# Ordering of the last unit's output phase on the Vector engine against output stores still reading the shared image buffer

A Trainium2 kernel in raw Bass, reviewed for correctness before it was run.

## The reference

~~~python
import numpy as np
import jax
import jax.numpy as jnp
def _softmax(x, axis=-1):
    return jax.nn.softmax(x, axis=axis)
def _gelu(x):
    return jax.nn.gelu(x, approximate=True)
def _silu(x):
    return jax.nn.silu(x)
def _sigmoid(x):
    return jax.nn.sigmoid(x)
def _layernorm(x, axis=-1, eps=1e-5):
    m = jnp.mean(x, axis=axis, keepdims=True)
    v = jnp.var(x, axis=axis, keepdims=True)
    return (x - m) / jnp.sqrt(v + eps)
def _scatter_add(tgt, idx, src, axis=0):
    return tgt.at[idx].add(src)
def _segment_sum(src, seg, n):
    return jax.ops.segment_sum(src, seg, n)
kernel_name = 'mk_conv_seq_d1_conv_nhwc768_943412'
def setup_inputs(seed: int = 0):
    np.random.seed(seed)
    _w = jnp.asarray
    def _rec_inputs():
        import jax
        import jax.numpy as jnp
        _gk = jax.random.key(seed)
        x = -4.65e-05 + 0.9999 * jax.random.normal(jax.random.fold_in(_gk, 1), (2, 128, 256, 768), jnp.float32)
        return x
    x = _rec_inputs()
    def _L0_conv_setup():
        import jax, jax.numpy as jnp
        import numpy as np
        DIM = 768
        N_BLOCKS = 8
        BLOCK = DIM // N_BLOCKS
        HIDDEN = BLOCK * 1
        LAMBDA = 0.01
        def _softshrink(x, lam):
            return jnp.sign(x) * jnp.maximum(jnp.abs(x) - lam, 0.0)
        key = jax.random.key(seed)
        ks = jax.random.split(key, 5)
        B, H, W = (2, 128, 256)
        x = jax.random.normal(ks[0], (B, H, W, DIM), dtype=jnp.float32)
        std = 0.02
        w1r = std * jax.random.truncated_normal(ks[1], -2.0, 2.0, (N_BLOCKS, BLOCK, HIDDEN), jnp.float32)
        w1i = std * jax.random.truncated_normal(ks[2], -2.0, 2.0, (N_BLOCKS, BLOCK, HIDDEN), jnp.float32)
        w2r = std * jax.random.truncated_normal(ks[3], -2.0, 2.0, (N_BLOCKS, HIDDEN, BLOCK), jnp.float32)
        w2i = std * jax.random.truncated_normal(ks[4], -2.0, 2.0, (N_BLOCKS, HIDDEN, BLOCK), jnp.float32)
        b1r = jnp.zeros((N_BLOCKS, HIDDEN), jnp.float32)
        b1i = jnp.zeros((N_BLOCKS, HIDDEN), jnp.float32)
        b2r = jnp.zeros((N_BLOCKS, BLOCK), jnp.float32)
        b2i = jnp.zeros((N_BLOCKS, BLOCK), jnp.float32)
        return {'x': x, 'w1r': w1r, 'w1i': w1i, 'b1r': b1r, 'b1i': b1i, 'w2r': w2r, 'w2i': w2i, 'b2r': b2r, 'b2i': b2i}
    _L0_conv_all = _L0_conv_setup()
    _L0_conv_in = {k: v for k, v in _L0_conv_all.items() if k in ('w1r', 'w1i', 'b1r', 'b1i', 'w2r', 'w2i', 'b2r', 'b2i', )}
    del _L0_conv_all
    return {
        "x": x,
        "L0_conv_w1r": _L0_conv_in["w1r"],
        "L0_conv_w1i": _L0_conv_in["w1i"],
        "L0_conv_b1r": _L0_conv_in["b1r"],
        "L0_conv_b1i": _L0_conv_in["b1i"],
        "L0_conv_w2r": _L0_conv_in["w2r"],
        "L0_conv_w2i": _L0_conv_in["w2i"],
        "L0_conv_b2r": _L0_conv_in["b2r"],
        "L0_conv_b2i": _L0_conv_in["b2i"],
    }
def reference(x, L0_conv_w1r, L0_conv_w1i, L0_conv_b1r, L0_conv_b1i, L0_conv_w2r, L0_conv_w2i, L0_conv_b2r, L0_conv_b2i):
    import jax
    import jax.numpy as jnp
    def _L0_conv_ref(x, w1r, w1i, b1r, b1i, w2r, w2i, b2r, b2i):
        import jax, jax.numpy as jnp
        import numpy as np
        DIM = 768
        N_BLOCKS = 8
        BLOCK = DIM // N_BLOCKS
        HIDDEN = BLOCK * 1
        LAMBDA = 0.01
        def _softshrink(x, lam):
            return jnp.sign(x) * jnp.maximum(jnp.abs(x) - lam, 0.0)
        B, H, W, D = x.shape
        residual = x
        xf = jnp.fft.rfft2(x, axes=(1, 2), norm='ortho')
        xf = xf.reshape(B, H, W // 2 + 1, N_BLOCKS, BLOCK)
        xr, xi = (jnp.real(xf), jnp.imag(xf))
        o1r = jnp.einsum('bhwns,nse->bhwne', xr, w1r) - jnp.einsum('bhwns,nse->bhwne', xi, w1i) + b1r
        o1i = jnp.einsum('bhwns,nse->bhwne', xr, w1i) + jnp.einsum('bhwns,nse->bhwne', xi, w1r) + b1i
        o1r = jax.nn.relu(o1r)
        o1i = jax.nn.relu(o1i)
        o2r = jnp.einsum('bhwne,nes->bhwns', o1r, w2r) - jnp.einsum('bhwne,nes->bhwns', o1i, w2i) + b2r
        o2i = jnp.einsum('bhwne,nes->bhwns', o1r, w2i) + jnp.einsum('bhwne,nes->bhwns', o1i, w2r) + b2i
        o2r = _softshrink(o2r, LAMBDA)
        o2i = _softshrink(o2i, LAMBDA)
        xc = (o2r + 1j * o2i).reshape(B, H, W // 2 + 1, D)
        out = jnp.fft.irfft2(xc, s=(H, W), axes=(1, 2), norm='ortho')
        return out + residual
    def _gn(v, G=32, eps=1e-5):
        B_, H_, W_, C_ = v.shape
        g = v.reshape(B_, H_, W_, G, C_ // G)
        m = jnp.mean(g, axis=(1, 2, 4), keepdims=True)
        s = jnp.var(g, axis=(1, 2, 4), keepdims=True)
        return ((g - m) / jnp.sqrt(s + eps)).reshape(v.shape)
    def _ln_c(v, eps=1e-6):
        m = jnp.mean(v, axis=-1, keepdims=True)
        s = jnp.var(v, axis=-1, keepdims=True)
        return (v - m) / jnp.sqrt(s + eps)
    def _ln_t(v, eps=1e-5):
        m = jnp.mean(v, axis=-1, keepdims=True)
        s = jnp.var(v, axis=-1, keepdims=True)
        return (v - m) / jnp.sqrt(s + eps)
    def _to_tokens(v):
        B_, H_, W_, C_ = v.shape
        return v.reshape(B_, H_ * W_, C_)
    def _from_tokens(t, like):
        return t.reshape(like.shape)
    x = _L0_conv_ref(x, L0_conv_w1r, L0_conv_w1i, L0_conv_b1r, L0_conv_b1i, L0_conv_w2r, L0_conv_w2i, L0_conv_b2r, L0_conv_b2i)
    return x
_drawn_inputs = setup_inputs
def setup_inputs(seed=0):
    import zlib
    import numpy as np
    out = dict(_drawn_inputs(seed))
    spreads = {'L0_conv_b1r': (0.0, 0.522),
     'L0_conv_b1i': (0.0, 0.521),
     'L0_conv_b2r': (0.0, 0.1),
     'L0_conv_b2i': (0.0, 0.1)}
    factors = {}
    for name, (base, spread) in spreads.items():
        noise = np.random.default_rng([zlib.crc32(name.encode()), seed]).standard_normal(out[name].shape)
        drawn = base * np.exp(spread * noise) if base else spread * noise
        out[name] = jnp.asarray(drawn.astype(out[name].dtype))
    for name, factor in factors.items():
        out[name] = (out[name] * factor).astype(out[name].dtype)
    return out
~~~

## The kernel before

This version failed with a data race:

~~~text
RaceCondition: Single-core race (core 0)
WRITE(X) without proper synchronization with prior op READ(X) that updates stored0 to 1920, but this WRITE only waited on stored0 >= 1904. The prior op is SDMA packets on HWDGE queue of SP (qSPDynamicHW) engines 0,1,2,3,4,5,6,7,8,9,10,11,12,13,14,15 (#2543 on engine 0).
Prior Instruction I-2810 :  SP DMACopy wait:S[row_added]>=1914 out=[dt.float32@out_set+22020768:[[768, 128], [98304, 16], [1, 96]]] in=[dt.float32@X_set+21504:[[24576, 128], [96, 16], [1, 96]]] queue=qSPDynamicHW mode=Copy oob_is_err=True cce_op=AluOpType.bypass single_packet=False ant_dge_precooked=True  update:S[stored0]+=16
Current Instruction I-4733 : DVE TensorTensor out=[dt.float32@X_set:R[DVE_tmp_4738][[24576, 128], [192, 128]]] in=[dt.float32@ps2_set:[[512, 128], [1, 128]], dt.float32@work_set+2048:[[2312, 128], [1, 128]]] op=AluOpType.add 
~~~

~~~python
from contextlib import ExitStack
import concourse.bass as bass
import numpy as np
from concourse import mybir
from concourse.alu_op_type import AluOpType as ALU
F32 = mybir.dt.float32
ACT = mybir.ActivationFunctionType
B, H, W, D = 2, 128, 256, 768
NB = 8
C = D // NB
WH = W // 2
K = H // 2 + 1
KM = H - K
NP = WH // 2
T = 2 * NP + 1
UNITS = B * NB
LAMBDA = 0.01
ROWS = 8
GROUPS = H // ROWS
BIAS = 2
SLOTS = 2
def dft_constants():
    h = np.arange(H)[:, None]
    w = np.arange(WH)[:, None]
    k = np.arange(K)[None, :]
    kw = np.concatenate([2 * np.arange(NP) + 1, 2 * np.arange(NP), [WH]])
    angle = 2 * np.pi * ((w * kw[None, :]) % W) / W
    a = np.stack([np.cos(angle), -np.sin(angle)], axis=2) / np.sqrt(W)
    a[:, -1, 1] = 0.0
    a = a.reshape(WH, 2 * T)
    angle = 2 * np.pi * ((h * k) % H) / H
    s, c = np.sin(angle) / np.sqrt(H), np.cos(angle) / np.sqrt(H)
    s[:, K - 1] = 0.0
    hf = np.concatenate([s, c, -s], axis=1)
    kh = np.concatenate([np.arange(K), -np.arange(1, KM + 1)])[:, None]
    angle = 2 * np.pi * ((kh * h.T) % H) / H
    hi = np.concatenate([np.cos(angle), np.sin(angle)], axis=1) / np.sqrt(H)
    wt = np.arange(WH)[None, :]
    def row(kw, im):
        angle = 2 * np.pi * ((kw * wt) % W) / W
        twice = 1.0 if kw in (0, WH) else 2.0
        return (-np.sin(angle) if im else np.cos(angle)) * twice / np.sqrt(W)
    odd = [row(2 * j + 1, im) for j in range(NP) for im in (0, 1)]
    even = [row(0, 0)] + [row(2 * j, im) for j in range(1, NP) for im in (1, 0)] + [row(WH, 0)]
    wi = np.concatenate([np.concatenate(odd), np.concatenate(even)], axis=1)
    every = np.concatenate([a, hf, hi, wi], axis=1)
    return np.ascontiguousarray(every, dtype=np.float32)
A0, HF0 = 0, 2 * T
HI0 = HF0 + 3 * K
WI0 = HI0 + 2 * H
NCONST = WI0 + 2 * WH
def build(nc, x, w1r, w1i, b1r, b1i, w2r, w2i, b2r, b2i, consts, out):
    xv = x.rearrange("b h (j w) (n c) -> b n w h j c", j=2, c=C)
    ov = out.rearrange("b h (j w) (n c) -> b n w h j c", j=2, c=C)
    with ExitStack() as ctx:
        def sb(name, shape):
            return ctx.enter_context(nc.sbuf_tensor(name, shape, F32))
        def sem(name):
            return ctx.enter_context(nc.semaphore(name))
        X = sb("X", [128, H, 2, C])
        YZ = sb("YZ", [128, 2 * T, C])
        const = sb("const", [128, NCONST])
        w1 = sb("w1", [C, 3, C])
        w2 = sb("w2", [C + 1, 3, C])
        b1 = sb("b1", [C, 2])
        work = sb("work", [128, 2312])
        def piece(at, *shape):
            n = int(np.prod(shape))
            v = work[:, at:at + n]
            names = "abc"[:len(shape)]
            return v.rearrange(f"p ({' '.join(names)}) -> p {' '.join(names)}", **dict(zip(names, shape)))
        Xs = piece(0, SLOTS, 2, H)
        o1 = piece(512, SLOTS, 2, H)
        Yr = piece(1024, SLOTS, 2, C)
        PiS = piece(1408, SLOTS, 2 * K)
        res = piece(1928, SLOTS, 2, C)
        A1 = piece(0, SLOTS, 2, H)
        A2 = piece(512, SLOTS, 2, H)
        fold = piece(1024, SLOTS, 2, H)
        G = piece(1536, SLOTS, 2 * H)
        Os = work[:, 2048:2048 + H]
        psum = [ctx.enter_context(nc.psum_tensor(f"ps{i}", [128, 512], F32)) for i in range(8)]
        P = psum[0:2]
        M1 = psum[2:4]
        M2 = psum[4:6]
        PA = psum[6:8]
        Acol = const[:, A0:A0 + 2 * T]
        SCS = const[:, HF0:HF0 + 3 * K]
        HIc = const[:, HI0:HI0 + H]
        HIs = const[:, HI0 + H:HI0 + 2 * H]
        WIo = const[:, WI0:WI0 + WH]
        WIe = const[:, WI0 + WH:WI0 + 2 * WH]
        def view(start, group, step, n):
            return bass.AP(tensor=YZ[:].tensor, offset=start * C,
                           ap=[[2 * T * C, 128], [group * C, 2], [step * C, n], [1, C]])
        Z_rows = view(0, 2 * NP + 1, 1, H)
        Z_im = view(1, 2 * NP - 1, 2, NP)
        Z_re = view(0, 2 * NP + 3, 2, NP)
        counted = {e: {n: sem(n) for n in names} for e, names in {
            "pe": ("h_done", "mix1_done", "mix2_done", "ih_done", "a_done", "iw_done"),
            "act": ("pi_ready", "o1_ready", "g_ready", "y_ready", "odd_ready"),
            "dve": ("xs_ready", "clip_ready", "z_ready", "a12_ready", "out_ready"),
            "pool": ("yr_ready", "fold_ready", "row_added"),
        }.items()}
        (h_done, mix1_done, mix2_done, ih_done, a_done, iw_done) = counted["pe"].values()
        (pi_ready, o1_ready, g_ready, y_ready, odd_ready) = counted["act"].values()
        (xs_ready, clip_ready, z_ready, a12_ready, out_ready) = counted["dve"].values()
        (yr_ready, fold_ready, row_added) = counted["pool"].values()
        weights_ready = sem("weights_ready")
        pool_waits = sem("pool_waits")
        const_in = sem("const_in")
        weights_in = sem("weights_in")
        x_in = sem("x_in")
        res_in = [sem(f"res_in{i}") for i in range(SLOTS)]
        stored = [sem(f"stored{i}") for i in range(SLOTS)]
        WEIGHT_DMAS = 8
        def made(n):
            return n + 1 + BIAS
        def freed(n):
            return n - SLOTS + 1 + BIAS
        block = ctx.enter_context(nc.Block())
        @block.sync
        def _(sp):
            def load_weights(n):
                for dst, src in ((w1[:, 0, :], w1r[n]), (w1[:, 1, :], w1i[n]),
                                 (w2[0:C, 1, :], w2r[n]), (w2[0:C, 2, :], w2i[n]),
                                 (b1[:, 0:1], b1r[n].rearrange("(c a) -> c a", a=1)),
                                 (b1[:, 1:2], b1i[n].rearrange("(c a) -> c a", a=1)),
                                 (w2[C:C + 1, 1, :], b2r[n].rearrange("(a c) -> a c", a=1)),
                                 (w2[C:C + 1, 2, :], b2i[n].rearrange("(a c) -> a c", a=1))):
                    sp.dma_start(dst, src).then_inc(weights_in, 16)
            def load_rows(b, n, g):
                rows = slice(g * ROWS, (g + 1) * ROWS)
                sp.dma_start(X[:, rows], xv[b, n][:, rows]).then_inc(x_in, 16)
            def finish_unit(v, b, n, nxt):
                sp.wait_ge(out_ready, made(C * v + C - 1))
                for g in range(GROUPS + 2):
                    if g < GROUPS:
                        for r in range(ROWS):
                            h = g * ROWS + r
                            if h >= SLOTS:
                                sp.wait_ge(row_added, freed(H * v + h))
                            sp.dma_start(res[:, h % SLOTS], xv[b, n][:, h]).then_inc(res_in[h % SLOTS], 16)
                    if 1 <= g <= GROUPS:
                        rows = slice((g - 1) * ROWS, g * ROWS)
                        sp.wait_ge(row_added, made(H * v + g * ROWS - 1))
                        sp.dma_start(ov[b, n][:, rows], X[:, rows]).then_inc(stored[(g - 1) % SLOTS], 16)
                    if g >= 2 and nxt is not None:
                        sp.wait_ge(stored[g % SLOTS], 16 * (GROUPS // SLOTS * v + (g - 2) // SLOTS + 1))
                        load_rows(*nxt, g - 2)
            def next_weights(u, n):
                sp.wait_ge(mix2_done, made(T * u + T - 1))
                load_weights(n)
            sp.dma_start(const[:], consts).then_inc(const_in, 16)
            for g in range(GROUPS):
                load_rows(0, 0, g)
            load_weights(0)
            sp.wait_ge(fold_ready, made(C - 1))
            for g in range(GROUPS):
                load_rows(1, 0, g)
            next_weights(0, 0)
            with sp.Fori(0, NB - 1) as k:
                finish_unit(2 * k, 0, k, (0, k + 1))
                next_weights(2 * k + 1, k + 1)
                finish_unit(2 * k + 1, 1, k, (1, k + 1))
                next_weights(2 * k + 2, k + 1)
            finish_unit(UNITS - 2, 0, NB - 1, None)
            finish_unit(UNITS - 1, 1, NB - 1, None)
            for s in range(SLOTS):
                sp.wait_ge(stored[s], 16 * (GROUPS // SLOTS) * UNITS)
        @block.tensor
        def _(pe):
            def h_sums(u, t, slot):
                pe.wait_ge(yr_ready, made(T * u + t))
                pe.matmul(P[slot][0:C, 0:2 * K], Yr[:, slot, 0, :], SCS[:, K:3 * K], start=True, stop=True)
                pe.matmul(P[slot][0:C, 2 * K:4 * K], Yr[:, slot, 1, :], SCS[:, 0:2 * K],
                          start=True, stop=True).then_inc(h_done, 1)
            def mix1(u, t, slot):
                pe.wait_ge(xs_ready, made(T * u + t))
                m = M1[slot]
                pe.matmul(m[0:C, 0:H], w1[:, 0, :], Xs[0:C, slot, 0, :], start=True, stop=False)
                pe.matmul(m[0:C, 0:H], w1[:, 2, :], Xs[0:C, slot, 1, :], start=False, stop=True)
                pe.matmul(m[0:C, H:2 * H], w1[:, 1, :], Xs[0:C, slot, 0, :], start=True, stop=False)
                pe.matmul(m[0:C, H:2 * H], w1[:, 0, :], Xs[0:C, slot, 1, :],
                          start=False, stop=True).then_inc(mix1_done, 1)
            def mix2(u, t, slot):
                pe.wait_ge(o1_ready, made(T * u + t))
                m = M2[slot][:, 0:2 * C]
                pe.matmul(m, o1[0:C + 1, slot, 0, :], w2[:, 1:3, :], start=True, stop=False)
                pe.matmul(m, o1[0:C, slot, 1, :], w2[0:C, 0:2, :], start=False, stop=True).then_inc(mix2_done, 1)
            def phase1(u):
                if not (isinstance(u, int) and u == 0):
                    pe.wait_ge(out_ready, made(C * (u - 1) + C - 1))
                h_sums(u, 0, 0)
                h_sums(u, 1, 1)
                pe.wait_ge(weights_ready, u + 1)
                mix1(u, 0, 0)
                def pair(t):
                    for d in range(2):
                        pe.wait_ge(xs_ready, freed(T * u + t + d))
                        h_sums(u, t + d, d)
                        pe.wait_ge(o1_ready, freed(T * u + t + d - 1))
                        mix1(u, t + d - 1, 1 - d)
                        pe.wait_ge(z_ready, freed(T * u + t + d - 2))
                        mix2(u, t + d - 2, d)
                with pe.Fori(1, NP) as i:
                    pair(2 * i)
                pe.wait_ge(xs_ready, freed(T * u + T - 1))
                h_sums(u, T - 1, 0)
                pe.wait_ge(o1_ready, freed(T * u + T - 2))
                mix1(u, T - 2, 1)
                pe.wait_ge(z_ready, freed(T * u + T - 3))
                mix2(u, T - 3, 0)
                pe.wait_ge(o1_ready, freed(T * u + T - 1))
                mix1(u, T - 1, 0)
                pe.wait_ge(z_ready, freed(T * u + T - 2))
                mix2(u, T - 2, 1)
                pe.wait_ge(z_ready, freed(T * u + T - 1))
                mix2(u, T - 1, 0)
            def ih(u, c, slot):
                pe.wait_ge(a12_ready, made(C * u + c))
                pe.wait_ge(g_ready, freed(C * u + c))
                for g in range(2):
                    p = P[slot][:, g * H:(g + 1) * H]
                    pe.matmul(p, A1[:, slot, g, :], HIc, start=True, stop=False)
                    last = pe.matmul(p, A2[:, slot, g, :], HIs, start=False, stop=True)
                last.then_inc(ih_done, 1)
            def a_forward(u, c, slot):
                pe.wait_ge(fold_ready, made(C * u + c))
                pe.wait_ge(y_ready, freed(C * u + c))
                pe.matmul(PA[slot][:, 0:H], fold[:, slot, 0, :], Acol[:, 0:H], start=True, stop=True)
                pe.matmul(PA[slot][:, H:2 * T], fold[:, slot, 1, :], Acol[:, H:2 * T],
                          start=True, stop=True).then_inc(a_done, 1)
            def iw(u, c, slot):
                pe.wait_ge(g_ready, made(C * u + c))
                pe.wait_ge(out_ready, freed(C * u + c))
                pe.matmul(M1[slot][:, 0:H], WIe, G[:, slot, H:2 * H], start=True, stop=True)
                pe.matmul(M1[slot][:, H:2 * H], WIo, G[:, slot, 0:H], start=True, stop=True).then_inc(iw_done, 1)
            def phase2(u, forward):
                def channel(c, slot, first=False):
                    ih(u, c, slot)
                    if forward:
                        a_forward(u + 1, c, slot)
                    if not first:
                        iw(u, c - 1, 1 - slot)
                channel(0, 0, first=True)
                channel(1, 1)
                with pe.Fori(1, C // 2) as i:
                    channel(2 * i, 0)
                    channel(2 * i + 1, 1)
                iw(u, C - 1, 1)
            for s in counted["pe"].values():
                pe.sem_inc(s, BIAS)
            pe.wait_ge(const_in, 16)
            with pe.Fori(0, C // 2) as i:
                a_forward(0, 2 * i, 0)
                a_forward(0, 2 * i + 1, 1)
            phase1(0)
            phase2(0, True)
            with pe.Fori(1, UNITS - 1) as u:
                phase1(u)
                phase2(u, True)
            phase1(UNITS - 1)
            phase2(UNITS - 1, False)
        @block.scalar
        def _(act):
            def copy_pi(u, t, slot):
                act.wait_ge(h_done, made(T * u + t))
                act.activation(PiS[0:C, slot], P[slot][0:C, 2 * K:4 * K], ACT.Copy).then_inc(pi_ready, 1)
            def relu(u, t, slot):
                act.wait_ge(mix1_done, made(T * u + t))
                act.activation(o1[0:C, slot, 0, :], M1[slot][0:C, 0:H], ACT.Relu, bias=b1[:, 0:1])
                act.activation(o1[0:C, slot, 1, :], M1[slot][0:C, H:2 * H], ACT.Relu,
                               bias=b1[:, 1:2]).then_inc(o1_ready, 1)
            def phase1(u):
                copy_pi(u, 0, 0)
                copy_pi(u, 1, 1)
                relu(u, 0, 0)
                def step(t, d, prior=True):
                    act.wait_ge(xs_ready, freed(T * u + t))
                    copy_pi(u, t, d)
                    if prior:
                        act.wait_ge(mix2_done, freed(T * u + t - 1))
                    relu(u, t - 1, 1 - d)
                step(2, 0, prior=False)
                step(3, 1)
                with act.Fori(2, NP) as i:
                    step(2 * i, 0)
                    step(2 * i + 1, 1)
                step(T - 1, 0)
                act.wait_ge(mix2_done, freed(T * u + T - 1))
                relu(u, T - 1, 0)
            def copy_y(u, c, slot):
                act.wait_ge(a_done, made(C * u + c))
                act.activation(YZ[:, :, bass.ds(c, 1)], PA[slot][:, 0:2 * T].rearrange("p (n a) -> p n a", a=1),
                               ACT.Copy).then_inc(y_ready, 1)
            def copy_g(u, c, slot):
                act.wait_ge(ih_done, made(C * u + c))
                act.wait_ge(iw_done, freed(C * u + c))
                act.activation(G[:, slot], P[slot][:, 0:2 * H], ACT.Copy).then_inc(g_ready, 1)
            def copy_odd(u, c, slot):
                act.wait_ge(iw_done, made(C * u + c))
                act.wait_ge(out_ready, made(C * u + c - 1))
                act.activation(Os, M1[slot][:, H:2 * H], ACT.Copy).then_inc(odd_ready, 1)
            def phase2(u, forward):
                act.wait_ge(row_added, H * u + BIAS)
                def channel(c, slot, first=False):
                    copy_g(u, c, slot)
                    if forward:
                        act.wait_ge(a12_ready, made(C * u + c))
                        copy_y(u + 1, c, slot)
                    if not first:
                        copy_odd(u, c - 1, 1 - slot)
                channel(0, 0, first=True)
                channel(1, 1)
                with act.Fori(1, C // 2) as i:
                    channel(2 * i, 0)
                    channel(2 * i + 1, 1)
                copy_odd(u, C - 1, 1)
            for s in counted["act"].values():
                act.sem_inc(s, BIAS)
            with act.Fori(0, C // 2) as i:
                copy_y(0, 2 * i, 0)
                copy_y(0, 2 * i + 1, 1)
            phase1(0)
            phase2(0, True)
            with act.Fori(1, UNITS - 1) as u:
                phase1(u)
                phase2(u, True)
            phase1(UNITS - 1)
            phase2(UNITS - 1, False)
        @block.vector
        def _(dve):
            def combine(u, t, slot):
                dve.wait_ge(pi_ready, made(T * u + t))
                pr, pi, xs = P[slot][0:C, 0:2 * K], PiS[0:C, slot], Xs[0:C, slot]
                dve.tensor_tensor(xs[:, :, 0:K], pr.rearrange("p (a k) -> p a k", a=2),
                                  pi.rearrange("p (a k) -> p a k", a=2), ALU.add)
                dve.tensor_tensor(xs[:, 0, K:H], pr[:, 1:1 + KM], pi[:, 1:1 + KM], ALU.subtract)
                dve.tensor_tensor(xs[:, 1, K:H], pi[:, K + 1:K + 1 + KM], pr[:, K + 1:K + 1 + KM],
                                  ALU.subtract).then_inc(xs_ready, 1)
            def clip(u, t, slot, m, z):
                dve.wait_ge(mix2_done, made(T * u + t))
                dve.tensor_scalar(z, m, LAMBDA, -LAMBDA, ALU.min, ALU.max).then_inc(clip_ready, 1)
            def shrink(u, t, slot, m, z):
                dve.wait_ge(clip_ready, made(T * u + t))
                dve.tensor_tensor(z, m, z, ALU.subtract).then_inc(z_ready, 1)
            def prepare(u):
                dve.wait_ge(weights_in, 16 * WEIGHT_DMAS * (u + 1))
                dve.tensor_scalar(w1[:, 2, :], w1[:, 1, :], -1.0, None, ALU.mult)
                dve.tensor_scalar(w2[0:C, 0, :], w2[0:C, 2, :], -1.0, None, ALU.mult)
                dve.memset(o1[C:C + 1, 0, 0, :], 1.0)
                dve.memset(o1[C:C + 1, 1, 0, :], 1.0).then_inc(weights_ready, 1)
            pairs = YZ[:].rearrange("p (k a) c -> p k a c", a=2)
            z_nyq = pairs[:, 2 * NP]
            mix2_out = [m[:, 0:2 * C].rearrange("p (a c) -> p a c", a=2) for m in M2]
            mix2_out_of = (mix2_out[0], mix2_out[1][:, ::-1])
            def z_of(j, d):
                return pairs[:, bass.ds(d * NP + j, 1)].rearrange("p k a c -> p (k a) c")
            def phase1(u):
                prepare(u)
                combine(u, 0, 0)
                combine(u, 1, 1)
                def step(t, i, d):
                    z = z_of(i - 1, d)
                    clip(u, t - 2, d, mix2_out_of[d], z)
                    dve.wait_ge(mix1_done, freed(T * u + t))
                    combine(u, t, d)
                    shrink(u, t - 2, d, mix2_out_of[d], z)
                with dve.Fori(1, NP) as i:
                    step(2 * i, i, 0)
                    step(2 * i + 1, i, 1)
                step(T - 1, NP, 0)
                z = z_of(NP - 1, 1)
                clip(u, T - 2, 1, mix2_out_of[1], z)
                shrink(u, T - 2, 1, mix2_out_of[1], z)
                m = mix2_out[0]
                clip(u, T - 1, 0, m, z_nyq)
                dve.wait_ge(clip_ready, made(T * u + T - 1))
                dve.tensor_tensor(z_nyq[:, 0], m[:, 0], z_nyq[:, 0], ALU.subtract)
                dve.tensor_tensor(z_nyq[:, 1], z_nyq[:, 1], m[:, 1], ALU.subtract).then_inc(z_ready, 1)
            def gather(u, c, slot):
                def at(v, n):
                    return v[:, :, :, bass.ds(c, 1)].rearrange("p g n a -> p g (n a)")
                dve.tensor_copy(A1[:, slot], at(Z_rows, H))
                a2 = A2[:, slot].rearrange("p g (n a) -> p g n a", a=2)
                dve.tensor_scalar(a2[:, :, :, 0], at(Z_im, NP), -1.0, None, ALU.mult)
                dve.tensor_copy(a2[:, :, :, 1], at(Z_re, NP)).then_inc(a12_ready, 1)
            def write_out(u, c, slot):
                dve.wait_ge(odd_ready, made(C * u + c))
                even = M1[slot][:, 0:H]
                for j, op in ((0, ALU.add), (1, ALU.subtract)):
                    o = X[:, :, j, bass.ds(c, 1)].rearrange("p h a -> p (h a)")
                    last = dve.tensor_tensor(o, even, Os, op)
                last.then_inc(out_ready, 1)
            def phase2(u, forward):
                dve.wait_ge(z_ready, made(T * u + T - 1))
                gather(u, 0, 0)
                gather(u, 1, 1)
                def channel(c, slot):
                    dve.wait_ge(ih_done, freed(C * u + c))
                    gather(u, c, slot)
                    if forward:
                        dve.wait_ge(fold_ready, made(C * (u + 1) + c - 2))
                    write_out(u, c - 2, slot)
                with dve.Fori(1, C // 2) as i:
                    channel(2 * i, 0)
                    channel(2 * i + 1, 1)
                for c in (C - 2, C - 1):
                    if forward:
                        dve.wait_ge(fold_ready, made(C * (u + 1) + c))
                    write_out(u, c, c % 2)
            for s in counted["dve"].values():
                dve.sem_inc(s, BIAS)
            phase1(0)
            phase2(0, True)
            with dve.Fori(1, UNITS - 1) as u:
                phase1(u)
                phase2(u, True)
            phase1(UNITS - 1)
            phase2(UNITS - 1, False)
        @block.gpsimd
        def _(pool):
            Y = YZ[:].rearrange("p (k a) c -> p k a c", a=2)
            def copy_yr(u, t, slot, k):
                pool.tensor_copy(Yr[:, slot], Y[:, bass.ds(k, 1)].rearrange("p k a c -> p (k a) c")
                                 ).then_inc(yr_ready, 1)
            def alone():
                pool.sem_inc(pool_waits, 1)
            def phase1(u, residual):
                pool.wait_ge(y_ready, made(C * u + C - 1))
                alone()
                copy_yr(u, 0, 0, 0)
                copy_yr(u, 1, 1, NP)
                if residual:
                    add_pair(u - 1, 0)
                with pool.Fori(1, NP) as i:
                    for d in range(2):
                        pool.wait_ge(h_done, freed(T * u + 2 * i + d))
                        copy_yr(u, 2 * i + d, d, i + d * NP)
                    if residual:
                        add_pair(u - 1, i)
                pool.wait_ge(h_done, freed(T * u + T - 1))
                alone()
                copy_yr(u, T - 1, 0, 2 * NP)
            def add_pair(v, i):
                for d in range(2):
                    pool.wait_ge(res_in[d], 16 * (NP * v + i + 1))
                    row = X[:, bass.ds(2 * i + d, 1)].rearrange("p h j c -> p (h j) c")
                    pool.tensor_tensor(row, row, res[:, d], ALU.add).then_inc(row_added, 1)
            def fold_channel(u, c, slot):
                pool.wait_ge(a_done, freed(C * u + c))
                lo, hi = (X[:, :, j, bass.ds(c, 1)].rearrange("p h a -> p (h a)") for j in (0, 1))
                pool.tensor_tensor(fold[:, slot, 0, :], lo, hi, ALU.subtract)
                pool.tensor_tensor(fold[:, slot, 1, :], lo, hi, ALU.add).then_inc(fold_ready, 1)
            def fold_unit(u):
                pool.wait_ge(x_in, 16 * GROUPS * (u + 1))
                alone()
                with pool.Fori(0, C // 2) as i:
                    fold_channel(u, 2 * i, 0)
                    fold_channel(u, 2 * i + 1, 1)
            for s in counted["pool"].values():
                pool.sem_inc(s, BIAS)
            fold_unit(0)
            phase1(0, residual=False)
            pool.wait_ge(xs_ready, made(T - 1))
            fold_unit(1)
            with pool.Fori(1, UNITS - 1) as u:
                phase1(u, residual=True)
                pool.wait_ge(xs_ready, made(T * u + T - 1))
                fold_unit(u + 1)
            phase1(UNITS - 1, residual=True)
            with pool.Fori(0, NP) as i:
                add_pair(UNITS - 1, i)
def kernel(x, L0_conv_w1r, L0_conv_w1i, L0_conv_b1r, L0_conv_b1i,
           L0_conv_w2r, L0_conv_w2i, L0_conv_b2r, L0_conv_b2i):
    import concourse.bacc as bacc
    from concourse.bass_utils import run_bass_kernel_spmd
    nc = bacc.Bacc("TRN2", target_bir_lowering=False, num_devices=1)
    arrays = {
        "x": x, "w1r": L0_conv_w1r, "w1i": L0_conv_w1i, "b1r": L0_conv_b1r, "b1i": L0_conv_b1i,
        "w2r": L0_conv_w2r, "w2i": L0_conv_w2i, "b2r": L0_conv_b2r, "b2i": L0_conv_b2i,
        "consts": dft_constants(),
    }
    arrays = {f"in_{k}": np.ascontiguousarray(v) for k, v in arrays.items()}
    args = [nc.dram_tensor(k, v.shape, F32, kind="ExternalInput").ap() for k, v in arrays.items()]
    out = nc.dram_tensor("out", (B, H, W, D), F32, kind="ExternalOutput").ap()
    build(nc, *args, out)
    r = run_bass_kernel_spmd(nc, [arrays], core_ids=[0])
    return r.results[0]["out"]
~~~

## The change

The kernel runs a 2-D real DFT, a block-diagonal complex MLP with softshrink, and the inverse DFT, one (batch, block) unit at a time, through a single buffer `X` that holds first a unit's input and later the previous unit's output. In every unit but the last, the Vector engine's writes into `X` are held back by the fold of the next unit's input, which itself waits for the stores that freed `X`. The last unit has no following fold, so its output phase now waits directly on both `stored` semaphores for all stores of the earlier units before it gathers and writes.

~~~diff
--- before.py
+++ after.py
@@ -394,8 +394,11 @@
                     last = dve.tensor_tensor(o, even, Os, op)
                 last.then_inc(out_ready, 1)
             def phase2(u, forward):
                 dve.wait_ge(z_ready, made(T * u + T - 1))
+                if not forward:
+                    for s in stored:
+                        dve.wait_ge(s, 16 * (GROUPS // SLOTS) * u)
                 gather(u, 0, 0)
                 gather(u, 1, 1)
                 def channel(c, slot):
                     dve.wait_ge(ih_done, freed(C * u + c))
~~~

## The check

The check is the build for the chip, then a run in the instruction-level simulator with its race detector on. The run must end, and the outputs must be finite and agree with the reference within bounds. The ways it can end:

A. it passes
B. a data race: two accesses to the same memory (SBUF, PSUM or DRAM) that nothing orders, a PSUM bank conflict among them
C. a semaphore race: a wait that different increments can meet, or an increment or clear that is not ordered with a wait and can change what the wait sees
D. deadlock or hang: instructions wait on each other for ever, whether the build finds the cycle, the simulator stops, or the run times out
E. NaN or inf turns up in an output or on the way
F. wrong values: finite, but they differ from the reference by more than the check allows
G. a read of memory that was never written or still holds another tile's data, or an access out of bounds
H. the build refuses the kernel: no space, an operand or instruction that the hardware rules do not allow, or a check of the builder such as low-precision accumulation
I. the chip stops the program with an error

## The review, before the run

**`X` in the last unit, the place changed.** The reported pair was unit 14's store of rows 112–119 (offset 21504 = 14·8·192, group 14) against the first `write_out` of unit 15.
- With `forward` true, `fold_ready` for u+1 implies `x_in`. That implies `load_rows`, which SP issues in `finish_unit` only after `sp.wait_ge(stored[g % SLOTS], ...)`.
- `finish_unit(UNITS - 2, 0, NB - 1, None)` issues no such load or wait, and phase 2 of unit 15 waits for no fold. Of the units that have stores before them, the chain was therefore missing only here.
- The earlier 1904 fits completion through the later `res` loads, which covers stores up to group 13. Groups 14 (`stored0`) and 15 (`stored1`) were both open.

**Count.** `GROUPS // SLOTS` = 8 stores per semaphore per unit, each adding 16, so 128 per unit. The new wait is 16·8·15 = 1920, the full sum for units 0–14 on each semaphore. Several stores may be in flight on one semaphore, but only completion of all of them gives 1920. The Trainium skill's page "DMA: Bandwidth & Descriptors" warns about partial counts from overlapping DMAs, and a wait for the whole sum is not exposed to that. Unit 15's stores cannot contribute, because SP issues them after `out_ready` of unit 15, behind this wait. Both slots are waited on.

**Deadlock.** Reaching 1920 needs `row_added` = 2 + 128·15.
- Pool gives this in `phase1(UNITS - 1, residual=True)`: `add_pair(14, 0)`, then i = 1..63, which is 64 pairs or 128 rows.
- Those steps need `h_done`, `y_ready` and `res_in`, none of which depends there on Vector work behind the new wait; `h_done` is served by phase 1 of unit 15, which the Vector engine has finished issuing before that wait.
- SP's `next_weights(14, 7)` precedes `finish_unit(14)` and needs only `mix2_done` of unit 14. No cycle.

**Pool and residual for unit 15.** `add_pair(15, i)` waits for `res_in`, whose load follows `out_ready`, so it comes after every `write_out` and after unit 14's stores. The first two `res` loads have no `row_added` wait. They are covered because ACT's `act.wait_ge(row_added, H * u + BIAS)` precedes `odd_ready` and then `out_ready`. Final `res_in` is 16·64·16 = 16384 per slot, only one step beyond unit 14's 15360. SP's closing wait is 2048 = 16·128.

**Overlays in `work`.**
- `G` (1536–2047) and `Os` (2048–2175) overlap `res` (1928–2311). The `row_added` wait covers entry; `out_ready` covers exit.
- `A1`/`A2` overlay `Xs`/`o1`. `mix2_done` for the last t puts all PE reads behind.
- `PiS` under `G` is ordered through `a12_ready` and `ih_done`.

**PSUM without the forward steps.**
- `ih` waits `g_ready` freed, and `iw` waits `out_ready` freed.
- `copy_odd` and `write_out` on one `M1` bank are ordered by `odd_ready`. `copy_odd` of the next channel uses the other bank.
- `start=True` groups within a bank run one after the other, so clearing the bank's bits loses nothing, by the skill's "PSUM — Partial Sum Buffer".

**Numerics and layout.**
- Forward: odd kw use lo−hi, even kw use lo+hi. `combine` yields (c − is) for k = 0..64 and the conjugate for −1..−63.
- Inverse: even rows start at 129 as re0, im2, re2, …, re128, matching `even` in `dft_constants`. Row 257 holds −im128, so the Nyquist product has the right sign.
- Softshrink is m − clip(m). `b2` enters through the ones row of `o1`, set again each unit by `prepare`. `w2[C, 0]` is never read.

**Build.** `stored` is in scope and `u` is the integer 15. ACT already issues three consecutive waits at the start of phase 2.

Least trust: the tail after the first `write_out` of unit 15, which the earlier run never showed. Its code paths largely repeat those of unit 14, and the dependence on the missing fold is now replaced.

A 91%, B 3%, C 1.5%, D 1%, E 0.5%, F 1.5%, G 0.5%, H 0.5%, I 0.5%.
Forecast: A.

## The result

The version passed the check.

## Why

**The race reported before.** The X side of the prior DMA starts at `X_set+21504`, and 21504 = 112·192, so it reads rows 112–119, which is group 14. The `out` offset 22020768 equals 112·196608 + 672, so it belongs to batch 0 and block 7, which is unit 14. Its update to 1920 is the 120th increment of 16 on `stored0`: 15 units of 8. The race is therefore unit 14's last `stored0` store against a write of `write_out` in unit 15.

**What ordered the other units.** In a forward unit, `write_out` stands behind `dve.wait_ge(fold_ready, made(C * (u + 1) + c - 2))`. Pool folds only after `x_in`, and in `finish_unit` SP loads each group of rows only after `sp.wait_ge(stored[g % SLOTS], ...)`. `finish_unit(UNITS - 2, 0, NB - 1, None)` makes no such load, so of the units that have stores before them only the last lacks that chain.

**What the new wait gives.** `dve.wait_ge(s, 16 * (GROUPS // SLOTS) * u)` is 16·8·15 = 1920 on each of the two semaphores, the exact total of units 0–14. Unit 15's stores cannot help to reach it, since SP issues them after `sp.wait_ge(out_ready, made(C * v + C - 1))`. The earlier run shows 1904 was not enough; this run shows that 1920 on both is.

**Why it does not hang.** In the Vector code the wait follows all of `phase1(UNITS - 1)`. Pool adds unit 14's rows inside its own phase 1 of unit 15: 64 pairs, 128 rows. Those steps need only `h_done`, `y_ready` and `res_in`, none of which depends there on Vector work behind the new wait. SP reaches `finish_unit(UNITS - 2, ...)` after `next_weights(14, 7)`, which waits only for `mix2_done` of unit 14.

**Slips that would break it (not run).**
- With `u - 1` the value is 1792, below the 1904 that already failed, and the race stays.
- With `u + 1`, or `made(...)` and its bias of 2, the value exceeds 1920. The Vector wait stands before `write_out`. SP's wait on `out_ready` stands before unit 15's stores. The Vector engine would wait for those stores and SP for that output.
- Before `phase1(UNITS - 1)` it would also hang. Pool's `add_pair` at i = 2 stands behind `h_done` for t = 2, which needs `xs_ready` from the stopped Vector engine.
- With `stored[0]` alone, group 15's store, issued later on `stored[1]`, would have no wait of its own.

**The residual buffer.** `G` and `Os` overlap `res` in `work`. ACT enters behind `act.wait_ge(row_added, H * u + BIAS)`, so unit 14's adds are done before `G` is written. SP refills `res` for unit 15 only after the last `out_ready`. `add_pair(UNITS - 1, i)` starts at `res_in` = 16·961 = 15376, so it cannot be met by unit 14's loads, which end at 15360.

**Not settled.** The tool does not say which waits gave the 1904. Completion of the later `res` loads on the same queue is the likely source, since those in the g = 15 pass follow the stores of groups 12 and 13, and 1904 is the increment of unit 14's group 12. Whether a wait on `stored[1]` alone would have satisfied the detector is not run. The cost in time is not shown either.

## On a chip

The Trainium skill's "VectorE: DVE Perf Modes" warns that dense completion increments from several engines can deadlock a trn2 chip, and this kernel's code increments semaphores from PE, ACT, DVE and Pool on nearly every step; nothing shown tells whether its rate is high enough. `res_in` counts to 16384 by the code, and nothing shown states the largest value a chip semaphore holds. No chip run is shown.

## The review in hindsight

The forecast of a pass was right. Two steps decided it. The count found 1920 to be the exact total of units 0–14 on both semaphores, with unit 15's stores unable to contribute. The walk through Pool's `add_pair` and SP's `next_weights(14, 7)` showed that 1920 is reached without anything behind the new wait.

The review also decoded offset 21504 as group 14 and saw that group 15 on `stored1` was open as well, which is why the loop over both semaphores matters and not only the one the tool named.

One sentence is loose as written: "Final `res_in` is 16·64·16 = 16384 per slot, only one step beyond unit 14's 15360". The final value lies 64 increments, one unit's worth, beyond 15360. It is the first wait of unit 15, 15376, that lies one step beyond. The conclusion does not change, because every wait of `add_pair(15, i)` still exceeds what unit 14 can supply.

## What to carry to other kernels

When ordering on a shared buffer comes indirectly, through the next trip's loads, look at the trip that has no successor: the peeled last call may lose the whole chain. Repair it with a wait on the full sum of the completion increments, on every semaphore over which the transfers alternate, since the race report here named only one of them. Then check that the value can be reached by work that does not stand behind the new wait, and that no later transfer can help to meet it.
